# A change to a kernel

A Trainium2 kernel in raw Bass. Each change is traced through the code before it is run; then its result is given, and at the end why.

## The inputs

From the reference program:

~~~python
kernel_name = 'mk_early_fusion_d1_tok_img1024_r4_737e49'
~~~

The reference program's inputs, by name, type and shape:

~~~text
x: float32 [64, 3, 96, 96]
txt: float32 [64, 128, 256]
L0_tok_W: float32 [768, 256]
L0_tok_b: float32 [256]
L0_tok_cls_token: float32 [1, 1, 256]
L0_tok_pos_embedding: float32 [1, 37, 256]
L0_tok_gamma: float32 [256]
L0_tok_beta: float32 [256]
L0_attn_W_qkv: float32 [768, 256]
L0_attn_b_qkv: float32 [768]
L0_attn_W_out: float32 [256, 256]
L0_attn_b_out: float32 [256]
L0_ffn_router_w: float32 [64, 256]
L0_ffn_w_gate: float32 [64, 256, 192]
L0_ffn_w_up: float32 [64, 256, 192]
L0_ffn_w_down: float32 [64, 192, 256]
L0_ffn_ws_gate_up: float32 [256, 384]
L0_ffn_ws_down: float32 [192, 256]
~~~

## The kernel

This version passes the check below. Parts that the changes do not touch are left out, as marked.

~~~python
import concourse.bass as bass
from concourse import mybir
from contextlib import ExitStack
fp32 = mybir.dt.float32
i32 = mybir.dt.int32
u32 = mybir.dt.uint32
ALU = mybir.AluOpType
ACT = mybir.ActivationFunctionType
AX = mybir.AxisListType
P = 128
D = 256
KC = D // P
IMG = 37
TXT = 128
T = IMG + TXT
PK = 768 // P
NH = 16
HD = D // NH
HALF = NH // 2
ROWS = NH * T
NT = -(-ROWS // P)
HROWS = HALF * T
# ... lines 23 to 64 left out
def early_fusion_kernel(nc, patches, txt, w_tok, b_tok, cls, pos, gamma, beta, w_qkv, b_q, b_k, b_v, w_out, b_out,
                        router, w_gate, w_up, w_down, ws_gate_up, ws_down, out, n_batch):
    tokens = n_batch * T
    ctx = ExitStack()
    with ctx:
# ... lines 70 to 75 left out
        inverses = nc.dram_tensor("inverses", (NT, P), fp32).ap()
# ... lines 77 to 91 left out
        IDENT = sb("IDENT", [P, P])
# ... lines 93 to 119 left out
        VZ = [sb(f"VZ{n}", [P, 2, NH * 2 * HD]) for n in range(RING)]
        S = [sb(f"S{n}", [P, NT, T]) for n in range(2)]
        E = [sb(f"E{n}", [P, NT, T]) for n in range(2)]
        PR = sb("PR", [P, NT, T])
# ... lines 124 to 158 left out
        inv = sb("inv", [P, NT])
        LINE = sb("LINE", [NT, P])
        RD = sb("RD", [P, KC, T])
# ... lines 162 to 218 left out
        banks = [ctx.enter_context(nc.psum_tensor(f"bank{n}", [P, 512], fp32)) for n in range(8)]
        bS, bT, bI, bF, bX, bY = banks[0:3], banks[3], banks[4], banks[5], banks[6], banks[7]
        bG, bU, bD, bR, bM = (bX, bS[0]), (bY, bS[1]), (bF, bS[2]), bT, bI
# ... lines 222 to 227 left out
        s_fp, FP = sem("s_fp"), 4
        s_fd, FD = sem("s_fd"), 5
        s_fa, FA = sem("s_fa"), 6
# ... lines 231 to 254 left out
        s_inv, s_turned, s_line, s_filed, s_rd = [sem(what) for what in ("s_inv", "s_turned", "s_line", "s_filed", "s_rd")]
        s_bd, BD = sem("s_bd"), 26
# ... lines 257 to 272 left out
        def batches(eng, body):
            for i in range(-1, n_batch + 3):
# ... lines 275 to 283 left out
        def stored(eng):
            eng.wait_ge(s_zero, 32)
            for s in s_xrow, s_out:
                for n in range(2):
                    eng.wait_ge(s[n], 32 * len(range(n, n_batch, 2)))
# ... lines 289 to 294 left out
        TRIOS = (n_batch + PACKED - 1) // PACKED
# ... lines 296 to 299 left out
        def known(i):
            return isinstance(i, int)
        def has(i):
            return not known(i) or 0 <= i < n_batch
        def ahead(eng, s, value, batch):
            if not known(batch) or batch >= 0:
                eng.wait_ge(s, value)
# ... lines 307 to 309 left out
        def _(sp):
            for dst, src in ((WT[:, :, :], w_tok.rearrange("(k p) n -> p k n", p=P)),
# ... lines 312 to 316 left out
                             (GAM[:, :], gamma.partition_broadcast(TRIO)),
                             (BET[:, :], beta.partition_broadcast(TRIO)),
                             (BO[:, :], b_out.partition_broadcast(P)),
                             (BQ[:, :], b_q), (BK[:, :], b_k), (BV[:, :], b_v)):
                sp.dma_start(dst, src).then_inc(s_wts, 16)
            for at in range(0, TRIO, IMG):
                sp.dma_start(POSB[at:at + IMG, :], pos[0, :, :]).then_inc(s_wts, 16)
                sp.dma_start(BT[at:at + 1, :], cls[0, :, :]).then_inc(s_wts, 16)
                sp.dma_start(BT[at + 1:at + IMG, :], b_tok.partition_broadcast(IMG - 1)).then_inc(s_wts, 16)
            sp.wait_ge(s_z, 2)
            sp.dma_start(x_rows[tokens:tokens + CAP, :], ZR[:, :]).then_inc(s_zero, 16)
            sp.dma_start(out[tokens:tokens + CAP, :], ZR[:, 0:D]).then_inc(s_zero, 16)
            sp.wait_ge(s_setup, 3)
            def gated():
                sp.sem_inc(s_gate_s, 1)
            def load_patches(n):
                if n:
                    sp.wait_ge(s_gp, n)
                gated()
                for b in of_trio(n):
                    at = IMG * ((b + PACKED - 1) % PACKED)
                    sp.dma_start(PT[:, :, at + 1:at + IMG], patches[bass.ds(b, 1), :, :, :].rearrange("a p k n -> p (a k) n"))\
                        .then_inc(s_patch[n % 2], 16)
            def load_text(b, r):
                ahead(sp, s_bd, BD * (b - RING) + 2, b - RING if known(b) else b)
                gated()
                sp.dma_start(H[r][:, 0, :], txt[bass.ds(b, 1), :, :].rearrange("a p n -> p (a n)")).then_inc(s_txt[r], 16)
            def load_image(b, r):
                n, at = (b + PACKED - 1) // PACKED, IMG * ((b + PACKED - 1) % PACKED)
                ahead(sp, s_bd, BD * (b - RING) + 2, b - RING)
                gated()
                sp.wait_ge(s_gg, 4 * n + 4)
                gated()
                sp.dma_start(H[r][0:IMG, 1, :], HP[at:at + IMG, :]).then_inc(s_txt[r], 16)
            def diagonal(b, half):
                sp.wait_ge(s_fa, FA * b + 2 + half)
                gated()
                ahead(sp, s_score, NG * b, b - 1 if known(b) else b)
                gated()
                for h in range(HALF * half, HALF * half + HALF):
                    dst, at = (QA, T * h) if h < HALF else (QB, LEAD + T * (h - HALF))
                    p = HD * (h % HALF)
                    sp.dma_start(dst[p:p + HD, at:at + T], QT[p:p + HD, h // HALF, :]).then_inc(s_diag, 16)
            def file_inverses(b):
                sp.wait_ge(s_line, b + 1)
                gated()
                sp.dma_start(inverses, LINE[:, :]).then_inc(s_filed, 16)
            def spread_inverses(b):
                sp.wait_ge(s_filed, 16 * (b + 1))
# ... lines 366 to 374 stand in the diff
                sp.dma_start(out[bass.ds(b * T + IMG, TXT), :], OT[r % 2][:, 0, :]).then_inc(s_out[r % 2], 16)
                sp.dma_start(out[bass.ds(b * T, IMG), :], OT[r % 2][0:IMG, 1, :]).then_inc(s_out[r % 2], 16)
            def store_x(b, r):
                sp.wait_ge(s_bd, BD * b + 18)
                gated()
                sp.dma_start(x_rows[bass.ds(b * T + IMG, TXT), :], X2[r % 2][:, 0, :]).then_inc(s_xrow[r % 2], 16)
                sp.dma_start(x_rows[bass.ds(b * T, IMG), :], X2[r % 2][0:IMG, 1, :]).then_inc(s_xrow[r % 2], 16)
            def pack(b, r):
                n, at = (b + PACKED - 1) // PACKED, (b + PACKED - 1) % PACKED
                sp.wait_ge(s_bd, BD * b + 26)
                gated()
                if n >= 2:
                    sp.wait_ge(s_packed[n % 2], PS * (n // 2))
                    gated()
                sp.dma_start(PACK[n % 2][IMG * at:IMG * at + IMG, :], SLOT[r % 2][0:IMG, 1, :]).then_inc(s_pack[n % 2][at], 16)
            def iteration(i, r):
                if i == -1:
                    load_patches(0)
                    load_text(0, 0)
# ... lines 394 to 412 stand in the diff
                    load_image(i + 2, (r + 2) % RING)
                if has(i - 3):
                    pack(i - 3, (r - 3) % RING)
            def load_expert(e, k):
                if not known(e) or e >= EB:
                    sp.wait_ge(s_down, e - EB + 1)
                gated()
                for w, src, p in ((WG, w_gate, P), (WU, w_up, P), (WD, w_down, FC)):
                    sp.dma_start(w[k][:, :, :], src[bass.ds(e, 1), :, :].rearrange("a (p k) n -> p (a k) n", p=p))\
                        .then_inc(s_ew[k], 16)
            batches(sp, iteration)
            sp.wait_ge(s_cnt, CN * n_batch)
            sp.wait_ge(s_c2, C2 * n_batch)
            sp.wait_ge(s_cd, CD * n_batch)
            sp.wait_ge(s_list, NT * n_batch)
            sp.wait_ge(s_prob, NT * n_batch)
            for e in range(EB):
                load_expert(e, e)
            with sp.Fori(1, NE // EB) as n:
                for k in range(EB):
                    load_expert(n * EB + k, k)
            stored(sp)
        @block.gpsimd
        def _(pool):
            done = [0]
            def const(ins):
                done[0] += 1
                ins.then_inc(s_const, 1)
            const(pool.memset(IDENT[:, :], 0.0))
            const(pool.memset(TRI[:, :], 1.0))
            const(pool.memset(ONES[:, :], 1.0))
            const(pool.memset(PAD[:, :, :], 1.0))
            const(pool.memset(PW[:, :], -0.5))
            const(pool.memset(tiny[:, :], -TINY))
            const(pool.iota(CST[:, :], [[-CAP, NE]], base=FAR, channel_multiplier=0, allow_small_or_imprecise_dtypes=True))
            const(pool.iota(tokf[:, :], [[0, 1]], base=IMG, channel_multiplier=1, allow_small_or_imprecise_dtypes=True))
            const(pool.iota(packf[:, :], [[0, 1]], base=-(PACKED - 1) * T, channel_multiplier=1,
                            allow_small_or_imprecise_dtypes=True))
            const(pool.memset(third[:, :], float(T - IMG)))
            for t in PACK:
                const(pool.iota(t[:, :], [[0, 8]], base=FAR, channel_multiplier=0))
            pool.wait_ge(s_const, done[0])
            const(pool.affine_select(out=IDENT[:, :], in_=IDENT[:, :], compare_op=ALU.not_equal, fill=1.0, base=0,
# ... lines 456 to 554 left out
            def back_scale(b):
                pool.wait_ge(s_bd, BD * b + 6)
# ... lines 557 to 577 left out
            def back_slots(b, r, lo, hi):
                pool.wait_ge(s_bd, BD * b + 26)
# ... lines 580 to 606 left out
            assert (n_batch - 1) % PACKED == 0
            def packed(i, k):
                n, at = divmod(i - 4, PACKED)
                if 0 <= PACKED * n < n_batch and PACKED * at + k < 8:
# ... lines 611 to 660 left out
                    refine2(i, r, 0)
                if has(i - 2):
                    back_scale(i - 2)
                if has(i):
                    refine2(i, r, 1)
            batches(pool, iteration)
            back_tokens(n_batch - 1, (n_batch - 1) % RING)
            back_slots(n_batch - 1, (n_batch - 1) % RING, 0, 8)
            for i in range(n_batch + 3, n_batch + 6):
                for k in range(PACKED):
                    packed(i, k)
            for n in range(2):
                pool.wait_ge(s_slot[n], SL * len(range(n, n_batch, 2)))
                pool.wait_ge(s_packed[n], PS * len(range(n, (n_batch - 1) // PACKED + 1, 2)))
            pool.dma_start(ids_i[:, :], slot_token.rearrange("(e c) n -> e (c n)", e=NE)).then_inc(s_ids, 16)
            pool.wait_ge(s_idt, 2)
            def gather(e):
                if e >= EB:
                    pool.wait_ge(s_y, e - EB + 1)
                pool.indirect_dma_start(XG[e % EB][:, :], None, x_rows, bass.IndirectOffsetOnAxis(ids_t[:, e:e + 1], 0))\
                    .then_inc(s_xg[e % EB], 16)
            def add(e):
                pool.indirect_dma_start(out, bass.IndirectOffsetOnAxis(ids_a[:, e:e + 1], 0), Y[e % EB][:, :], None,
                                        compute_op=ALU.add).then_inc(s_add, 16)
            def add_pair(j):
                pool.wait_ge(s_moved, j + 1)
                pool.wait_ge(s_sum, j + 1)
                if j:
                    pool.wait_ge(s_add, 32 * j)
                gated()
                add(2 * j + 1)
                add(2 * j)
            stored(pool)
            for e in range(EB):
                gather(e)
            for j in range(NE // 2):
                add_pair(j)
                for e in (2 * j + EB, 2 * j + EB + 1):
                    if e < NE:
                        gather(e)
            pool.wait_ge(s_add, 16 * NE)
        @block.scalar
        def _(act):
            act.wait_ge(s_setup, 3)
            def front_xt(b):
                act.wait_ge(s_fp, FP * b + 1)
                act.activation(XT[:, :, :], chunks(bF, KC, T), ACT.Copy).then_inc(s_fa, 1)
            def front_q(b):
                act.wait_ge(s_fp, FP * b + 2)
                ahead(act, s_diag, DG * b, b - 1 if known(b) else b)
                for k in range(KC):
                    act.activation(QT[:, k, :], chunks(bF, KC, T)[:, k, :], ACT.Identity, bias=BQ[:, k:k + 1]).then_inc(s_fa, 1)
            def front_k(b):
                act.wait_ge(s_fp, FP * b + 3)
                ahead(act, s_fg, FG * b, b - 1 if known(b) else b)
                for k in range(KC):
                    act.activation(KT[:, k, :], chunks(bF, KC, T)[:, k, :], ACT.Identity, bias=BK[:, k:k + 1],
                                   accum_out=ks[:, k:k + 1]).then_inc(s_fa, 1)
            def front_v(b, r):
                act.wait_ge(s_fp, FP * b + 4)
                ahead(act, s_bp, BP * (b - RING) + 1, b - RING if known(b) else b)
                for c, lo, hi, g, at in ((0, 0, P, HALF, 0), (1, 0, IMG, HALF // 2, 0), (1, UPPER, UPPER + IMG, HALF // 2, HALF // 2)):
                    v = chunks(bF, 2, D)[lo:hi, c, 2 * HD * at:2 * HD * (at + g)].rearrange("p (g a d) -> p g a d", g=g, a=2)
                    z = VZ[r][lo:hi, c, 4 * HD * at:4 * HD * (at + g)].rearrange("p (g q d) -> p g q d", g=g, q=4)
                    last = act.activation(z[:, :, 0:4:3, :], v, ACT.Copy)
                last.then_inc(s_fa, 1)
            def exps(i, r, g):
                if g == 0:
                    ahead(act, s_up, UP * (i - 1) + 10, i - 1 if known(i) else i)
                    ahead(act, s_prob, NT * (i - 1), i - 2 if known(i) else i)
                act.wait_ge(s_take, NT * i + GROUP * (g + 1))
                for t in range(GROUP * g, GROUP * (g + 1)):
                    act.activation(E[r % 2][:, t, :], chunks(bS[g % 3], GROUP, T)[:, t % GROUP, :], ACT.Exp,
                                   bias=nb[:, t:t + 1], scale=-1.0, accum_out=sz[:, t:t + 1]).then_inc(s_exp, 1)
            def count(i, r, n, tiles):
                for t in tiles:
                    if t in (0, AHEAD):
                        half = t // AHEAD
                        act.wait_ge(s_up, UP * i + (5 + 5 * half, 12 + 2 * half)[n])
                    if t % 2 == 0 and (n or t or not known(i) or i):
                        act.wait_ge(s_cnt, CN * i + NT * n + max(t - 2, 0))
                    act.activation(JK[:, t % 4, :], S[r % 2][:, t, :], ACT.Sign, bias=(t0, t1)[n][:, t:t + 1],
                                   scale=-1.0, accum_out=(c0, c1)[n][:, t:t + 1]).then_inc(s_cnt, 1)
            def third_count(i, g):
                if g == BY_ACT[0]:
                    ahead(act, s_turn, TN * (i - 1) + 2 * len(SETS), i - 1)
                act.wait_ge(s_xp, NG * i + g + 1)
                for k in range(GROUP):
                    t = GROUP * g + k
                    n = GROUP * share(i, BY_ACT, g) + k
                    if n >= 3:
                        act.wait_ge(s_c2, n - 2)
                    act.activation(JL[:, n % 3, :], X[(NG * i + g) % DEEP][:, k, :], ACT.Sign, bias=tiny[:, :], scale=-1.0,
                                   accum_out=c2[:, t:t + 1]).then_inc(s_c2, 1)
            def transposed(i, n):
                act.wait_ge(s_tr, TR_N * i + n + 1)
                if n == 0:
                    ahead(act, s_bp, BP * (i - 1) + 1, i - 1)
                if len(QUADS[n]) == 4:
                    a, x = 2, 2 * P
                    dst = PTT[:, 0:MIXED * P * 2].rearrange("p (a x) -> p a x", a=2)[:, :, x * n:x * n + x]
                    act.activation(dst, bT[:, :].rearrange("p (a x) -> p a x", a=a), ACT.Copy).then_inc(s_trt, 1)
                else:
                    act.activation(PTT[:, MIXED * P * 2:NT * P], bT[:, 0:P], ACT.Copy).then_inc(s_trt, 1)
                if n % 2:
                    at, w = 4 * P * (n // 2), min(4, PAIRS - 4 * (n // 2)) * P
                    act.activation(PTI[0:UPPER + IMG, at:at + w], bI[0:UPPER + IMG, 0:w], ACT.Copy).then_inc(s_tri, 1)
            def line(b):
# ... lines 769 to 775 stand in the diff
            def back_tanh(b):
                act.wait_ge(s_bp, BP * b + 4)
                act.activation(TH[:, :, :], chunks(bX, NF, T)[0:FC], ACT.Tanh, scale=0.5).then_inc(s_ba, 1)
            def back_weights(b):
                act.wait_ge(s_bd, BD * b + 15)
                act.activation(nl[:, :], L8[:, :, 0], ACT.Copy, scale=-1.0).then_inc(s_ba, 1)
                act.wait_ge(s_ba, BA * b + 3)
                for c in range(2):
                    act.activation(EX[:, c, :], chunks(bY, 2, NE)[:, c, :], ACT.Exp, bias=nl[:, c:c + 1]).then_inc(s_ba, 1)
                for c in range(2):
# ... lines 786 to 793 stand in the diff
                    back_xt(i - 3)
                if has(i):
                    exps(i, r, 1)
                if has(i - 1):
                    third_count(i - 1, 0)
                if has(i - 3):
                    back_tanh(i - 3)
                if has(i - 2):
                    transposed(i - 2, 0)
                if has(i - 1):
                    third_count(i - 1, 1)
                    third_count(i - 1, 2)
                if has(i):
# ... lines 807 to 812 stand in the diff
                    transposed(i - 2, 1)
                if has(i):
                    exps(i, r, 4)
                if has(i + 1):
                    front_q(i + 1)
                if has(i - 3):
                    back_weights(i - 3)
                if has(i - 2):
                    transposed(i - 2, 2)
                if has(i):
                    count(i, r, 0, range(0, AHEAD))
                if has(i - 2):
                    transposed(i - 2, 3)
                if has(i + 1):
                    front_k(i + 1)
                if has(i):
                    exps(i, r, 5)
                    exps(i, r, 6)
                if has(i - 2):
                    transposed(i - 2, 4)
                if has(i + 1):
                    front_v(i + 1, (r + 1) % RING)
                if has(i - 2):
                    transposed(i - 2, 5)
                if has(i):
                    count(i, r, 0, range(AHEAD, NT))
                    count(i, r, 1, range(0, AHEAD))
                    count(i, r, 1, range(AHEAD, NT))
            batches(act, iteration)
            def rows(e, k):
                act.wait_ge(s_er, e + 1)
                ahead(act, s_gu, 2 * e - 2, e - 2 if known(e) else e)
                act.activation(XE[k % 2][:, :, :], chunks(bR, KC, P), ACT.Copy).then_inc(s_ex, 1)
            def gate(e, k):
                act.wait_ge(s_gu, 2 * e + 1)
                ahead(act, s_he, 2 * e - 3, e - 2 if known(e) else e)
                act.activation(TE[k % 2][:, :, :], chunks(bG[k % 2], NF, P)[0:FC], ACT.Tanh, scale=0.5).then_inc(s_te, 1)
            def expert(e, k, j):
                if not known(e) or e + 1 < NE:
                    gate(e + 1, k + 1)
                if not known(e) or e + 2 < NE:
                    rows(e + 2, k + 2)
            rows(0, 0)
            gate(0, 0)
            rows(1, 1)
            experts(act, expert)
        @block.vector
        def _(dve):
# ... lines 861 to 868 left out
            def front_embed(n):
# ... lines 870 to 872 left out
                dve.tensor_tensor(TK[:, :], bF[0:TRIO, 0:D], POSB[:, :], ALU.add).then_inc(s_gd, 1)
# ... lines 874 to 1006 left out
            def doubt(i):
                dve.wait_ge(s_flag, i + 1)
                dve.tensor_scalar(flag[:, :], bT[0:1, 0:1], -1.0, float(ROWS), ALU.mult, ALU.add).then_inc(s_sel, 1)
# ... lines 1010 to 1015 left out
                    with dve.Fori(0, NG) as g:
                        dve.sem_clear(s_slow)
                        n = 0
                        for k in range(GROUP):
                            dve.tensor_scalar(W[k], S[r % 2][:, bass.ds(g * GROUP + k, 1), :].rearrange("p a n -> p (a n)"),
                                              -1.0, None, ALU.mult).then_inc(s_slow, 1)
                        for rnd in range(ROUNDS + 1):
                            n += GROUP
                            for k in range(GROUP):
                                dve.wait_ge(s_slow, n - GROUP + 1 + k)
                                dve.max(W8[:, k, :], W[k]).then_inc(s_slow, 1)
                            if rnd < ROUNDS:
                                n += GROUP
                                for k in range(GROUP):
                                    dve.wait_ge(s_slow, n - GROUP + 1 + k)
                                    dve.match_replace(W[k], W8[:, k, :], W[k], LOW).then_inc(s_slow, 1)
                        n += GROUP
                        dve.wait_ge(s_slow, n)
                        dve.tensor_copy(WL[:, :, 0:1], W8[:, :, 0:1]).then_inc(s_slow, 1)
                        dve.wait_ge(s_slow, n + 1)
                        for k in range(GROUP):
                            dve.match_replace(W[k], WL[:, k, :], W[k], LOW).then_inc(s_slow, 1)
                        for k in range(GROUP):
                            dve.wait_ge(s_slow, n + 2 + k)
                            dve.scalar_tensor_tensor(PR[:, bass.ds(g * GROUP + k, 1), :].rearrange("p a n -> p (a n)"), W[k], GONE,
                                                     E[r % 2][:, bass.ds(g * GROUP + k, 1), :].rearrange("p a n -> p (a n)"),
                                                     ALU.is_lt, ALU.mult,
                                                     accum_out=den[:, bass.ds(g * GROUP + k, 1)]).then_inc(s_slow, 1)
                        dve.wait_ge(s_slow, n + 1 + 2 * GROUP)
                dve.sem_inc(s_sure, 1)
            def mask(i, r, lo, hi):
                if lo == 0:
                    dve.wait_ge(s_sel, SEL * i + 5)
                    dve.wait_ge(s_exp, EX_N * (i + 1))
                    ahead(dve, s_tr, TR_N * i, i - 1)
                    ahead(dve, s_inv, i, i - 1)
                for t in MORDER[lo:hi]:
                    dve.scalar_tensor_tensor(PR[:, t, :], S[r % 2][:, t, :], TV[:, t:t + 1], E[r % 2][:, t, :],
                                             ALU.is_le, ALU.mult, accum_out=den[:, t:t + 1]).then_inc(s_prob, 1)
            def inverse(b):
                dve.wait_ge(s_sure, b + 1)
                dve.wait_ge(s_prob, NT * (b + 1))
                ahead(dve, s_turned, b, b - 1)
# ... lines 1059 to 1065 stand in the diff
                dve.wait_ge(s_bp, BP * b + 2)
                dve.tensor_tensor(HM[:, :, :], chunks(bX, 2, D), H[r][:, :, :], ALU.add).then_inc(s_bd, 1)
            def back_stats(b):
                dve.wait_ge(s_bd, BD * b + 2)
                dve.bn_stats(bst[:, 0, :], HM[:, 0, :]).then_inc(s_bd, 1)
                dve.bn_stats(bst[:, 1, :], HM[:, 1, :]).then_inc(s_bd, 1)
            def back_aggr(b):
                dve.wait_ge(s_bd, BD * b + 4)
                gated()
                dve.bn_aggr(bmv[:, 0, :], bst[:, 0, :]).then_inc(s_bd, 1)
                dve.bn_aggr(bmv[:, 1, :], bst[:, 1, :]).then_inc(s_bd, 1)
            def back_norm(b, r):
                dve.wait_ge(s_bg, BG * b + 2)
                ahead(dve, s_xrow[r % 2], of_ring(b - 2, r % 2, 2, 32), b - 2 if known(b) else b)
                for c in range(2):
                    dve.tensor_scalar(X2[r % 2][:, c, 0:D], HM[:, c, :], bmv[:, c, 0:1], brs[:, c:c + 1],
                                      ALU.subtract, ALU.mult).then_inc(s_bd, 1)
            def back_glu(b):
                dve.wait_ge(s_ba, BA * b + 2)
                g = chunks(bX, NF, T)[0:FC]
                dve.scalar_tensor_tensor(TH[:, :, :], TH[:, :, :], 1.0, g, ALU.add, ALU.mult).then_inc(s_bd, 1)
            def back_glu2(b):
                u = chunks(bY, NF, T)[0:FC]
                dve.wait_ge(s_bd, BD * b + 9)
                dve.wait_ge(s_bp, BP * b + 5)
                dve.scalar_tensor_tensor(HT[:, :, :], TH[:, :, :], 0.5, u, ALU.mult, ALU.mult).then_inc(s_bd, 1)
            def back_out(b, r):
                ahead(dve, s_out[r % 2], of_ring(b - 2, r % 2, 2, 32), b - 2 if known(b) else b)
                dve.wait_ge(s_bp, BP * b + 6)
                dve.tensor_tensor(OT[r % 2][:, :, :], chunks(bX, 2, D), HM[:, :, :], ALU.add).then_inc(s_bd, 1)
            def back_top(b):
                dve.wait_ge(s_bp, BP * b + 7)
                gated()
                for c in range(2):
                    dve.max(L8[:, c, :], chunks(bY, 2, NE)[:, c, :]).then_inc(s_bd, 1)
            def back_top2(b):
                dve.wait_ge(s_bd, BD * b + 13)
                gated()
                for c in range(2):
                    dve.match_replace(MR[:, c, :], L8[:, c, :], chunks(bY, 2, NE)[:, c, :], LOW).then_inc(s_bd, 1)
            def back_top3(b):
                dve.wait_ge(s_bd, BD * b + 15)
                dve.scalar_tensor_tensor(MK[:, :, :], MR[:, :, :], GONE, PAD[:, :, :], ALU.is_lt, ALU.mult).then_inc(s_bd, 1)
# ... lines 1109 to 1111 left out
            def back_weights2(b, r):
                dve.wait_ge(s_bd, BD * b + 17)
                share = r8[:, :].rearrange("p (c n) -> p c n", n=1).to_broadcast([P, 2, NE])
                dve.tensor_tensor(X2[r % 2][:, :, D:XW], EX[:, :, :], share, ALU.mult).then_inc(s_bd, 1)
            cum = bY[:, 2 * NE:5 * NE].rearrange("p (c n) -> p c n", c=3)
# ... lines 1117 to 1120 left out
            def back_place2(b):
                dve.wait_ge(s_bd, BD * b + 19)
# ... lines 1123 to 1127 left out
            def back_place3(b):
                dve.wait_ge(s_bd, BD * b + 22)
                dve.tensor_tensor(MR[:, :, :], MR[:, :, :], KEEP[:, :, :], ALU.mult).then_inc(s_bd, 1)
            def back_slots(b):
                dve.wait_ge(s_bd, BD * b + 23)
# ... lines 1133 to 1135 left out
            def back_slots2(b, r):
# ... lines 1137 to 1140 left out
                dve.wait_ge(s_bd, BD * b + 25)
# ... lines 1142 to 1306 left out
            def diagonal_of(e):
                gated()
                dve.tensor_scalar(DIAG, IDENT[:, :], IDF[:, column(e)], None, ALU.mult).then_inc(s_diag2, 1)
# ... lines 1310 to 1324 left out
                    hidden(e + 1, k + 1)
                if k % 2 == 0:
                    if not known(e) or e >= 2:
                        sum_of_both((k - 2) % EB, j - 1)
                    diagonal_of(e)
                else:
                    same_tokens(e, j)
                    moved_away(e, j)
                dve.wait_ge(s_down, e + 1)
                ahead(dve, s_add, 32 * (j - EB // 2 + 1), e - EB if known(e) else e)
                dve.tensor_scalar(Y[k][:, :], bD[k % 2][:, 0:D], XG[k][:, bass.ds(e + D, 1)], None, ALU.mult).then_inc(s_y, 1)
            hidden(0, 0)
            experts(dve, expert)
            sum_of_both((NE - 2) % EB, NE // 2 - 1)
        @block.tensor
        def _(pe):
            pe.wait_ge(s_bo, 2)
            for k in range(KC):
                last = pe.matmul(bX[:, 0:D], BVR[:, k, :], WO[:, k, :], start=(k == 0), stop=(k == KC - 1))
            last.then_inc(s_bv, 1)
            pe.wait_ge(s_setup, 3)
            for k in range(KC):
                pe.matmul(bI[:, D * k:D * k + D], VZ[0][:, 0, 0:P], WO[:, k, :], start=True, stop=True)
            def front_embed(n):
                pe.wait_ge(s_patch[n % 2], 16 * sum(len(of_trio(m)) for m in range(n % 2, n + 1, 2)))
                if n == 1:
                    pe.wait_ge(s_gd, 1)
                elif n:
                    pe.wait_ge(s_fa, FA * (PACKED * n - PACKED))
                for k in range(PK):
                    last = pe.matmul(bF[0:TRIO, 0:D], PT[:, k, :], WT[:, k, :], start=(k == 0), stop=(k == PK - 1))
                last.then_inc(s_gp, 1)
            def front_xt(b):
                if trio(b + PACKED):
                    pe.wait_ge(s_gd, 4 * (b // PACKED + 1) + 1)
                elif b == 0:
                    pe.wait_ge(s_gd, 1)
                ahead(pe, s_fa, FA * b, b - 1)
                pe.wait_ge(s_fd, FD * b + 5)
                for c in range(2):
                    n, lo, hi = parts(c)
                    for k in range(KC):
                        last = pe.transpose(chunks(bF, KC, T)[:, k, lo:hi], XN[0:n, c, P * k:P * k + P], IDENT[0:n, 0:n])
# ... lines 1368 to 1373 stand in the diff
                        last = pe.matmul(chunks(bF, KC, T)[:, m, :], WQ[:, k, at:at + P], XT[:, k, :],
                                         start=(k == 0), stop=(k == KC - 1))
                last.then_inc(s_fp, 1)
            def front_v(b):
                pe.wait_ge(s_fa, FA * b + 5)
                for k in range(KC):
                    pe.matmul(chunks(bF, 2, D)[:, 0, :], XT[:, k, IMG:T], WQ[:, k, 2 * D:3 * D], start=(k == 0), stop=(k == KC - 1))
                for lo, at in ((0, 0), (UPPER, P)):
                    for k in range(KC):
                        last = pe.matmul(chunks(bF, 2, D)[lo:lo + IMG, 1, at:at + P], XT[:, k, 0:IMG],
                                         WQ[:, k, 2 * D + at:2 * D + at + P], start=(k == 0), stop=(k == KC - 1),
                                         skip_group_check=True)
                last.then_inc(s_fp, 1)
            def scores(i, g):
                if g == 0:
                    pe.wait_ge(s_diag, DG * (i + 1))
                    pe.wait_ge(s_fg, FG * (i + 1))
                if g >= 3:
                    pe.wait_ge(s_take, NT * i + GROUP * (g - 2))
                    pe.wait_ge(s_exp, EX_N * i + GROUP * (g - 2))
                elif g == 0:
                    ahead(pe, s_take, NT * i, i - 1 if known(i) else i)
                    ahead(pe, s_exp, EX_N * i, i - 1 if known(i) else i)
                for t in range(GROUP * g, GROUP * (g + 1)):
                    o = chunks(bS[g % 3], GROUP, T)[:, t % GROUP, :]
                    if t <= MIXED:
                        last = pe.matmul(o, QA[:, P * t:P * t + P], KZ[:, 0, :], start=True, stop=(t < MIXED))
                    if t >= MIXED:
                        at = P * (t - MIXED)
                        last = pe.matmul(o, QB[:, at:at + P], KZ[:, 1, :], start=(t > MIXED), stop=True)
                last.then_inc(s_score, 1)
            def transposes(i, n):
                rows = PR[:, :, :].rearrange("p t n -> p (t n)")
                if n == 0:
                    pe.wait_ge(s_sure, i + 1)
                if TR_N * i + n > 0:
                    pe.wait_ge(s_trt, TR_N * i + n)
                if n % 2 == 0 and TRI_N * i + n // 2 > 0:
                    pe.wait_ge(s_tri, TRI_N * i + n // 2)
                for k, t in enumerate(QUADS[n]):
                    pe.wait_ge(s_prob, NT * i + 4 * n + k + 1)
                    pe.transpose(bT[:, P * k:P * k + P], PR[:, t, IMG:T], IDENT[:, :])
                for p in range(2 * n, min(2 * n + 2, PAIRS)):
                    at = P * (p % 4)
                    if p == 0:
                        pe.matmul(bI[UPPER:UPPER + IMG, at:at + P], PR[:, MIXED, 0:IMG], IDENT[:, :],
                                  start=True, stop=True, skip_group_check=True)
                    else:
                        hi = (MIXED + p) * T + IMG
                        pe.transpose(bI[0:UPPER + IMG, at:at + P], rows[:, hi - UPPER - IMG:hi], IDENT[:, :])
                    last = pe.transpose(bI[0:IMG, at:at + P], PR[:, p, 0:IMG], IDENT[:, :])
                last.then_inc(s_tr, 1)
            def sure(i):
                pe.wait_ge(s_sel, SEL * i + 12)
# ... lines 1428 to 1436 stand in the diff
                ahead(pe, s_bd, BD * (i - 1) + 11, i - 1)
                for hf in range(KC):
                    o = chunks(bX, KC, T)[:, hf, :]
                    skip = MIXED * P * hf
                    for n, (a, c) in enumerate(((0, 0), (0, 1), (1, 0), (1, 1))):
                        for g in range(4):
                            h = HALF * hf + 2 * g + a
                            p = PTT[:, T * h:T * h + T] if c == 0 else PTI[:, T * h - skip:T * h - skip + T]
                            last = pe.matmul(o[2 * HD * g:2 * HD * (g + 1)], VZ[r][:, c, 2 * HD * h:2 * HD * (h + 1)], p,
                                             start=(n == 0), stop=(n == 3), skip_group_check=True)
                last.then_inc(s_bp, 1)
            def back_proj(b):
                pe.wait_ge(s_bd, BD * b + 1)
                for c in range(2):
                    lo = IMG if c == 0 else 0
                    for k in range(KC):
                        last = pe.matmul(chunks(bX, 2, D)[:, c, :], CT[:, k, lo:lo + P], WO[:, k, :],
# ... lines 1454 to 1460 stand in the diff
                    for k in range(KC):
                        last = pe.transpose(chunks(bY, KC, T)[:, k, lo:hi], X2[r % 2][0:n, c, P * k:P * k + P], IDENT[0:n, 0:n])
                last.then_inc(s_bp, 1)
            def back_glu(b):
                pe.wait_ge(s_ba, BA * b + 1)
                for n, bank in enumerate((bX, bY)):
                    for f in range(NF):
                        for k in range(KC):
                            at = FF * n + FC * f
                            last = pe.matmul(chunks(bank, NF, T)[0:FC, f, :], WSG[:, k, at:at + FC], X2T[:, k, :],
                                             start=(k == 0), stop=(k == KC - 1))
                    last.then_inc(s_bp, 1)
            def back_down(b):
                pe.wait_ge(s_bd, BD * b + 10)
                for c in range(2):
                    lo = IMG if c == 0 else 0
                    for f in range(NF):
                        last = pe.matmul(chunks(bX, 2, D)[:, c, :], HT[:, f, lo:lo + P], WSD[:, f, :],
                                         start=(f == 0), stop=(f == NF - 1))
                last.then_inc(s_bp, 1)
            def back_route(b):
                for c in range(2):
                    lo = IMG if c == 0 else 0
                    for k in range(KC):
                        last = pe.matmul(chunks(bY, 2, NE)[:, c, :], X2T[:, k, lo:lo + P], WR[:, k, :],
                                         start=(k == 0), stop=(k == KC - 1))
                last.then_inc(s_bp, 1)
            def back_count(b):
                pe.wait_ge(s_bd, BD * b + 16)
                pe.wait_ge(s_ba, BA * b + 5)
                cum = bY[:, 2 * NE:5 * NE].rearrange("p (c n) -> p c n", c=3)
                pe.matmul(cum[:, 0, :], TRI[:, :], MK[:, 0, :], start=True, stop=False)
                pe.matmul(cum[:, 0, :], ONES[:, :], MK[:, 1, :], start=False, stop=True)
                pe.matmul(cum[:, 1, :], TRI[:, :], MK[:, 1, :], start=True, stop=True)
                pe.matmul(cum[:, 2, :], ONES[:, :], MK[:, 0, :], start=True, stop=False)
                pe.matmul(cum[:, 2, :], ONES[:, :], MK[:, 1, :], start=False, stop=True).then_inc(s_bp, 1)
            def iteration(i, r):
                if i == -1:
# ... lines 1499 to 1505 stand in the diff
                if has(i):
                    scores(i, 3)
                if has(i - 3):
                    back_glu(i - 3)
                if has(i):
                    scores(i, 4)
                if has(i - 3):
                    back_down(i - 3)
# ... lines 1514 to 1519 stand in the diff
                if has(i + 1):
                    front_qk(i + 1, 0)
                if has(i - 2):
                    transposes(i - 2, 2)
                if has(i):
                    scores(i, 5)
                if has(i - 3):
                    back_count(i - 3)
                if has(i - 2):
                    transposes(i - 2, 3)
                if has(i):
                    scores(i, 6)
                if has(i + 1):
                    front_qk(i + 1, 1)
                if has(i - 2):
                    transposes(i - 2, 4)
                if has(i + 1):
                    front_v(i + 1)
                if has(i - 2):
                    transposes(i - 2, 5)
                    values(i - 2, (r - 2) % RING)
                if has(i + 1):
                    scores(i + 1, 0)
                if has(i - 2):
                    back_proj(i - 2)
                if has(i - 1):
                    sure(i - 1)
                if trio(i + 5) and i > -1:
                    front_embed((i + 5) // PACKED)
                if has(i + 1):
                    scores(i + 1, 1)
                    scores(i + 1, 2)
            batches(pe, iteration)
            pe.wait_ge(s_idt, 1)
            pe.transpose(bI[:, 0:NE], ids_f[:, :], IDENT[0:NE, 0:NE]).then_inc(s_idp, 1)
            def rows(e, k):
                pe.wait_ge(s_xg[k], of_ring(e, k, EB, 16))
                ahead(pe, s_ex, e - 1, e - 2 if known(e) else e)
                for c in range(KC):
                    last = pe.transpose(chunks(bR, KC, P)[:, c, :],
                                        XG[k][:, 0:D].rearrange("p (n c) -> p c n", c=KC)[:, c, :], IDENT[:, :])
                last.then_inc(s_er, 1)
# ... lines 1562 to 1585 left out
            def expert(e, k, j):
# ... lines 1587 to 1590 left out
                if not known(e) or e + 2 < NE:
                    rows(e + 2, (k + 2) % EB)
# ... lines 1593 to 1595 left out
            rows(0, 0)
            gate_up(0, 0)
            rows(1, 1)
            experts(pe, expert)
            shared((NE - 1) % EB, NE // 2 - 1)
def kernel(x, txt, L0_tok_W, L0_tok_b, L0_tok_cls_token, L0_tok_pos_embedding, L0_tok_gamma, L0_tok_beta,
# ... lines 1602 to 1606 left out
    n_batch = x.shape[0]
    patches = np.asarray(x).reshape(n_batch, 3, 6, 16, 6, 16).transpose(0, 1, 3, 5, 2, 4).reshape(n_batch, PK, P, IMG - 1)
# ... lines 1609 to 1617 left out
    out = nc.dram_tensor("out", (n_batch * T + CAP, D), fp32, kind="ExternalOutput").ap()
    early_fusion_kernel(nc, *args.values(), out, n_batch)
    r = run_bass_kernel_spmd(nc, [arrays], core_ids=[0])
    return r.results[0]["out"][0:n_batch * T].reshape(n_batch, T, D)
~~~

## The check

Each version is built for the chip and then run in the instruction-level simulator with its race detector on. The run must end, and the outputs must be finite and agree with the reference within bounds. A version can fail by a data race, a semaphore race, a deadlock, NaN or inf, wrong values, a read of memory that it has not written, or a refusal by the build. The simulator fills memory that was never written with NaN and refuses most reads of bytes that still belong to an earlier tile.

## Change 1, to the kernel above

~~~diff
--- before.py
+++ after.py
@@ -366,9 +366,9 @@
                 gated()
                 ahead(sp, s_bd, BD * (b - 1) + 1, b - 1)
                 gated()
-                rows = inverses.rearrange("t p -> (t p)")[0:ROWS].rearrange("(k h n) -> h k n", k=KC, h=HALF)
-                for h in range(HALF):
-                    sp.dma_start(RD[HD * h:HD * h + HD, :, :], rows[h].partition_broadcast(HD)).then_inc(s_rd, 16)
+                rows = inverses.rearrange("t p -> (t p)")[0:ROWS].rearrange("(k h a n) -> h a k n", k=KC, h=HALF, a=1)
+                for k in range(KC):
+                    sp.dma_start(RD[:, k, :], rows[:, :, k, :].broadcast_to([HALF, HD, T])).then_inc(s_rd, 16)
             def store_out(b, r):
                 sp.wait_ge(s_bd, BD * b + 11)
                 gated()
@@ -394,19 +394,18 @@
                     load_text(1, 1)
                     load_patches(1)
                     load_image(0, 0)
-                if has(i - 2):
-                    file_inverses(i - 2)
                 if has(i - 3):
                     store_x(i - 3, (r - 3) % RING)
-                if has(i - 2):
-                    spread_inverses(i - 2)
-                if has(i - 3):
                     store_out(i - 3, (r - 3) % RING)
                 if has(i + 1):
                     diagonal(i + 1, 0)
                     diagonal(i + 1, 1)
+                if has(i - 2):
+                    file_inverses(i - 2)
                 if has(i + 2) and not (known(i) and i == -1):
                     load_text(i + 2, (r + 2) % RING)
+                if has(i - 2):
+                    spread_inverses(i - 2)
                 if trio(i + 7):
                     load_patches((i + 7) // PACKED)
                 if has(i + 2):
@@ -769,7 +768,7 @@
                 act.wait_ge(s_turned, b + 1)
                 if not known(b) or b:
                     act.wait_ge(s_filed, 16 * b)
-                act.activation(LINE[:, :], bY[0:NT, 3 * P:4 * P], ACT.Copy).then_inc(s_line, 1)
+                act.activation(LINE[:, :], bF[0:NT, 3 * P:4 * P], ACT.Copy).then_inc(s_line, 1)
             def back_xt(b):
                 act.wait_ge(s_bp, BP * b + 3)
                 act.activation(X2T[:, :, :], chunks(bY, KC, T), ACT.Copy).then_inc(s_ba, 1)
@@ -786,8 +785,6 @@
                     act.activation(e8[:, c, :], L8[:, c, :], ACT.Exp, bias=nl[:, c:c + 1],
                                    accum_out=s8[:, c:c + 1]).then_inc(s_ba, 1)
             def iteration(i, r):
-                if has(i - 2):
-                    line(i - 2)
                 if has(i):
                     exps(i, r, 0)
                 if has(i - 3):
@@ -807,6 +804,8 @@
                     exps(i, r, 2)
                 if has(i + 1):
                     front_xt(i + 1)
+                if has(i - 2):
+                    line(i - 2)
                 if has(i):
                     exps(i, r, 3)
                 if has(i - 2):
@@ -1059,7 +1058,7 @@
                 gated()
                 dve.reciprocal(inv[:, :], den[:, :]).then_inc(s_inv, 1)
             def back_ctx2(b):
-                dve.wait_ge(s_rd, 16 * HALF * (b + 1))
+                dve.wait_ge(s_rd, 16 * KC * (b + 1))
                 dve.wait_ge(s_bp, BP * b + 1)
                 dve.tensor_tensor(CT[:, :, :], chunks(bX, KC, T), RD[:, :, :], ALU.mult).then_inc(s_bd, 1)
             def back_res(b, r):
@@ -1368,6 +1367,8 @@
                 last.then_inc(s_fp, 1)
             def front_qk(b, which):
                 pe.wait_ge(s_fa, FA * b + (1 if which == 0 else 3))
+                if which == 0:
+                    ahead(pe, s_line, b - 2, b - 3 if known(b) else b)
                 for m in range(KC):
                     for k in range(KC):
                         at = D * which + P * m
@@ -1428,9 +1429,7 @@
                 pe.matmul(bT[0:1, 0:1], okc[:, :], ONES[:, 0:1], start=True, stop=True).then_inc(s_flag, 1)
             def turned(b):
                 pe.wait_ge(s_inv, b + 1)
-                if not known(b) or b >= 2:
-                    pe.wait_ge(s_bd, BD * (b - 2) + 20)
-                pe.transpose(bY[0:NT, 3 * P:4 * P], inv[:, :], IDENT[:, :]).then_inc(s_turned, 1)
+                pe.transpose(bF[0:NT, 3 * P:4 * P], inv[:, :], IDENT[:, :]).then_inc(s_turned, 1)
             def values(i, r):
                 pe.wait_ge(s_trt, TR_N * (i + 1))
                 pe.wait_ge(s_tri, TRI_N * (i + 1))
@@ -1454,7 +1453,6 @@
                                          start=(k == 0), stop=(k == KC - 1))
                 last.then_inc(s_bp, 1)
             def back_xt(b, r):
-                ahead(pe, s_line, b + 2, b if not known(b) or b + 1 < n_batch else -1)
                 pe.wait_ge(s_bd, BD * b + 8)
                 for c in range(2):
                     n, lo, hi = parts(c)
@@ -1499,7 +1497,6 @@
                     front_embed(0)
                     front_embed(1)
                 if has(i - 2):
-                    turned(i - 2)
                     transposes(i - 2, 0)
                 if has(i - 3):
                     back_xt(i - 3, (r - 3) % RING)
@@ -1514,6 +1511,7 @@
                 if has(i + 1):
                     front_xt(i + 1)
                 if has(i - 2):
+                    turned(i - 2)
                     transposes(i - 2, 1)
                 if has(i - 3):
                     back_route(i - 3)
~~~

### Trace

1. The hunks in order.
 - `spread_inverses`: 8 DMAs become 2, one per `k`, into `RD[:, k, :]`, on `s_rd`.
 - SP `iteration`: `file_inverses(i - 2)` moves behind both `diagonal` calls. `spread_inverses(i - 2)` moves behind `load_text(i + 2)`. `store_x` and `store_out` join.
 - ACT `line`: the source moves from bank `bY` to `bF[0:NT, 384:512]`.
 - ACT `iteration`: `line(i - 2)` moves from the top to behind `front_xt(i + 1)`.
 - DVE `back_ctx2`: the wait becomes `16 * KC * (b + 1)`.
 - PE `front_qk`: a new wait on `s_line` for `which == 0`.
 - PE `turned`: writes `bF` instead of `bY`, and loses its `s_bd` wait.
 - PE `back_xt`: loses its `s_line` wait.
 - PE `iteration`: `turned(i - 2)` moves from the top to right behind `front_xt(i + 1)`.

2. Spread values. ROWS = 16*165 = 2640, HALF = 8, KC = 2. `rows` is [8, 1, 2, 165] with flat index k*1320 + h*165 + n. `rows[:, :, k, :]` is [8, 1, 165], broadcast to [8, 16, 165]. In element order that is partition 16h + d, which is what the old per-`h` form wrote. The destination `RD[:, k, :]` is [128, 165], and 128*165 = 8*16*165 = 21120 elements. Whether the builder accepts a 2-D destination against a 3-D source of equal size is not printed. The repeated source is allowed: the Trainium skill's DMA page says a source may repeat.

3. The count on `s_rd`. Two DMAs per batch give 32, and `16 * KC * (b + 1)` is 32 for b = 0 and 64 for b = 1. Batch b+1's spread waits for `BD * b + 1`, which is back_ctx2(b), so two batches never fill one count. It matches.

4. Bytes in `bF`. NT = ceil(2640/128) = 21. `turned` writes rows 0 to 20, columns 384 to 511. `front_xt` and `front_qk` use 2*165 = 330 columns. `front_v` with `at = P` writes columns 384 to 511, but from row UPPER up. UPPER is not printed, but `start` partitions must be 32-aligned, and ACT reads `lo:hi` = UPPER:UPPER+IMG apart from 0:IMG, so the rows lie above 36. `front_v` at rows 0 to 36 writes columns 256 to 383. Its chunk 0 takes columns 0 to 255. No byte is shared by these writers with `turned`.

5. The bank is still shared. Is every access to `bF` in quadrant 0 ordered against the transpose in `turned`? The Trainium skill's PSUM page says that TensorE writing and ScalarE reading one bank and quadrant at once is a collision, even at disjoint columns, so columns do not settle this.

6. `line(i - 2)` against the next PE write. After `turned(i - 2)` the next `bF` writer is `front_qk(i + 1, 0)`. With b = i + 1 it waits `s_line` >= b - 2 = i - 1, and line(i - 2) brings `s_line` to exactly i - 1. For i = 2: the wait is 1, and line(0) gives 1. At the tail `has(i + 1)` is false, so no front writer follows. The next `turned` needs `s_inv`, whose `inverse` waits `s_turned`, but PE's `values` of the previous batch requires `s_trt` increments that ACT issues after `line`. That side closes.

7. `turned(i - 2)` against the ACT read before it. PE issues `front_xt(i + 1)`, whose last transpose increments `s_fp` to FP*(i+1)+1. ACT then runs `act.wait_ge(s_fp, FP * b + 1)` and `act.activation(XT[:, :, :], chunks(bF, KC, T), ACT.Copy).then_inc(s_fa, 1)`, reading `bF` on all 128 partitions. PE goes straight on to `turned(i - 2)`, whose only wait is `pe.wait_ge(s_inv, b + 1)`. The wait on `s_fa` sits in `front_qk`, after `turned`.

8. Could `s_inv` carry the order instead? It would need DVE's `inverse(i - 2)` to follow ACT's `front_xt(i + 1)`. The DVE iteration is left out, but the diff does not move it. In the version that passes, PE waited for `s_inv` of i - 2 at the top of iteration i, before its own `front_xt(i + 1)`. Had `inverse(i - 2)` depended on ACT's read, which depends on that PE `front_xt`, the passing version would have deadlocked. So `s_inv` cannot imply the read is finished.

9. Concrete trips. i = 2 is the first with `has(i - 2)`: PE `front_xt(3)`, then `turned(0)` into `bF[0:21, 384:512]` while ACT copies `bF` columns 0 to 329 to `XT`. This needs `has(3)`; the printed assertion `(n_batch - 1) % PACKED == 0` with three images packed gives 4, 7 and so on for any useful batch count. A middle trip i = 5 repeats it with front_xt(6) and turned(3). On the last trips `has(i + 1)` is false, so only `turned` runs. The access pair is write against read, same bank, same quadrant 0, with nothing between.

10. The removed waits on `bY`. `turned` no longer touches `bY`, so the `s_bd` wait with BD*(b-2)+20 and `back_xt`'s `s_line` wait protected only that use. `back_xt(b)` writes `bY` after `s_bd` BD*b+8. The last earlier `bY` readers were the previous batch's DVE place steps (up to about 20). Their order before `back_xt` was partly carried by the removed wait, which covered batch i-4 when `turned(i - 2)` ran at the top of iteration i, just before `back_xt(i - 3)`. What remains is BD*(i-3)+8 on `s_bd`, counted by the one DVE queue: every batch's increments are in queue order if DVE's batches are not interleaved across `s_bd`, and a value of BD*(i-3)+8 already includes all BD increments of batch i-4. That closes it.

11. SP order. `load_text(i + 2)` waits `s_bd` for BD*(i+2-RING)+2, and `spread_inverses(i - 2)` now sits behind it. If RING were 4, this waits on back_res(i - 2), which needs `s_rd` from the spread queued behind it: a hang at i = 2. RING is on a line left out. Parity uses such as `X2[r % 2]` fit 4 or 6, so this stays open. `diagonal(i + 1)` needs `scores(i)` and ACT's `front_q(i + 1)`, and neither waits for the spread.

12. Weighing. The unordered pair on `bF` is present at i = 2 on every batch count that reaches it, and step 8 excludes the only remaining ordering path. The possible SP hang depends on an unseen constant, and would stop the run only after `turned(0)` had been issued beside the ACT read. The rank of the DMA shape is low. The forecast is a data race, a PSUM bank conflict between PE's `turned` and ACT's `front_xt` copy.

Verdict before the run: it fails with a data race (chance of passing: 13 in 100).

### Result

The version failed with a data race.

~~~text
PsumBankConflict: PSUM bank conflict (core 0): Activation READ(bank5) and the earlier PE WRITE(bank5) both use PSUM bank 5, partitions 0-31, and nothing orders them: the earlier instruction is PE instruction #150 and engine Activation is only synchronized with PE instructions through #149.
Prior Instruction I-53987 :  PE Matmult wait:S[s_inv]>=1 out=[dt.float32@bank5_set+384:[[512, 21], [1, 128]]] in=[dt.float32@IDENT_set:[[128, 128], [1, 128]], dt.float32@inv_set:[[21, 128], [1, 21]]] start_tensor_calc=True stop_tensor_calc=True is_transpose=True tile_size=(128, 32) tile_position=(0, 0)  update:S[s_turned]++1
Current Instruction I-15633 : ACT Activation wait:S[s_fp]>=13 out=[dt.float32@XT_set:[[330, 128], [1, 330]]] in=[dt.float32@bank5_set:[[512, 128], [1, 330]], 0, 1, 0] func=ActivationFunctionType.Copy  update:S[s_fa]++1
~~~

## Trying a fix

Step 7 found it: PE #150 is `turned(0)`, and ACT's `s_fp`>=13 read is `front_xt(3)`; #149 excludes the transpose. A repair needs PE to wait for that read's `s_fa`. Step 11's SP hang is likely if RING is 4, so `spread_inverses` must precede `load_text`.

~~~diff
--- before.py
+++ after.py
@@ -403,8 +403,7 @@
                 if has(i - 2):
                     file_inverses(i - 2)
+                    spread_inverses(i - 2)
                 if has(i + 2) and not (known(i) and i == -1):
                     load_text(i + 2, (r + 2) % RING)
-                if has(i - 2):
-                    spread_inverses(i - 2)
                 if trio(i + 7):
                     load_patches((i + 7) // PACKED)
@@ -1430,4 +1429,6 @@
             def turned(b):
                 pe.wait_ge(s_inv, b + 1)
+                if not known(b) or b + 3 < n_batch:
+                    pe.wait_ge(s_fa, FA * (b + 3) + 1)
                 pe.transpose(bF[0:NT, 3 * P:4 * P], inv[:, :], IDENT[:, :]).then_inc(s_turned, 1)
             def values(i, r):
@@ -1512,8 +1513,9 @@
                     front_xt(i + 1)
                 if has(i - 2):
+                    transposes(i - 2, 1)
+                if has(i - 3):
+                    back_route(i - 3)
+                if has(i - 2):
                     turned(i - 2)
-                    transposes(i - 2, 1)
-                if has(i - 3):
-                    back_route(i - 3)
                 if has(i + 1):
                     front_qk(i + 1, 0)
~~~

PE now writes `bF` only after ACT's `front_xt` copy. The wait stands where `front_qk(i + 1, 0)` already waited for the same count, so it adds no cycle through unseen DVE order. At the tail, `values` has waited for ACT work issued after `front_v`. The spread needs nothing from `load_text(i + 2)`. The two-dimensional destination of the spread against its three-dimensional source, and the left-out lines, remain the risk. Chance of passing: 80 in 100.

The patched version passed the check.

The pass, not run on a chip, bears out the cure: the `s_fa` wait orders a real pair. "A repair needs PE to wait" is false: ACT's `front_xt` could wait for `s_turned` instead. The patch gives up `turned`'s place before `transposes(i - 2, 1)` and the spread's place behind `load_text`. The latter guessed at RING, and moving `turned` at DVE's order.

## Why change 1 failed

The rule that decides the case is bank and quadrant, not address. The message and the Trainium skill's PSUM page both state it. By that page a TensorE write overlapping a ScalarE read raises `PSUM_COLLISION` and mostly spoils the read, so a chip would be harmed whenever the two overlap in time (not run). Before the change the transpose went to `bY`, so `bF` had no such neighbour.

The trace in hindsight. The forecast was right, and steps 7 to 9 decided it. Step 8 soundly excluded `s_inv` as a hidden order. Step 9's batch count of 4 or 7 rested on PACKED being three, which is not printed; the message settles that batch 3 exists. Step 2's doubt about the DMA shapes is settled, since the patched version keeps them. Step 11's possible hang rested on the unprinted RING and stays open: the first run ended at the conflict, and the patched version does not have that order. Step 10's removed waits stay removed in the patched version.

To carry over. When a PE result moves to another PSUM bank, check every ScalarE or VectorE access to that bank and quadrant on both sides of the write, even at disjoint columns; a semaphore set by the PE instruction before the write does not cover the write.
